# A change to a kernel

A Trainium2 kernel in raw Bass. Each change is traced through the code before it is run; then its result is given, and at the end why.

## The inputs

From the reference program:

~~~python
kernel_name = 'mk_seq_preln_d1_jaxref_r8_666f2c'
~~~

The reference program's inputs, by name, type and shape:

~~~text
L0_attn_x: float32 [4, 1024, 128]
L0_attn_q_w: float32 [128, 128]
L0_attn_k_w: float32 [128, 128]
L0_attn_v_w: float32 [128, 128]
L0_attn_o_w: float32 [128, 128]
L0_ffn_Wqkv: float32 [6, 128, 3072]
L0_ffn_q_scale: float32 [6, 64]
L0_ffn_k_scale: float32 [6, 64]
L0_ffn_Wo: float32 [6, 1024, 128]
L0_ffn_ln_g: float32 [6, 128]
L0_ffn_ln_b: float32 [6, 128]
L0_ffn_W1: float32 [6, 128, 682]
L0_ffn_b1: float32 [6, 682]
L0_ffn_W2: float32 [6, 341, 128]
L0_ffn_b2: float32 [6, 128]
~~~

## The kernel

This version passes the check below. Parts that the changes do not touch are left out, as marked.

~~~python
import numpy as np
import concourse.bass as bass
from concourse import mybir
from contextlib import ExitStack
F32 = mybir.dt.float32
F32R = mybir.dt.float32r
BF16 = mybir.dt.bfloat16
ALU = mybir.AluOpType
# ... lines 9 to 15 stand in the diff
    def __init__(self, x, wqkv, q_scale, w1, wo):
        self.B, self.L, self.D = x.shape
        self.depth = wqkv.shape[0]
        self.inner = wqkv.shape[2] // 3
# ... lines 20 to 28 left out
START = 1
# ... lines 30 to 32 left out
def inverse_root(dve, y, x, xh, t, source, floor, op, step, base):
    dve.tensor_scalar(x, source, floor, None, op).then_inc(step, 1)
    dve.wait_ge(step, START + base + 1)
    dve.tensor_scalar(y.bitcast(I32), x.bitcast(I32), -0.5, float(0x5f3759df), ALU.mult, ALU.add).then_inc(step, 1)
    dve.tensor_scalar(xh, x, -0.5, None, ALU.mult).then_inc(step, 1)
    dve.wait_ge(step, START + base + 3)
    for k in range(3):
        dve.tensor_tensor(t, y, y, ALU.mult).then_inc(step, 1)
        dve.wait_ge(step, START + base + 4 + 3 * k)
        dve.tensor_tensor(t, t, xh, ALU.mult).then_inc(step, 1)
        dve.wait_ge(step, START + base + 5 + 3 * k)
        dve.scalar_tensor_tensor(y, t, 1.5, y, ALU.add, ALU.mult).then_inc(step, 1)
        dve.wait_ge(step, START + base + 6 + 3 * k)
class TokenNorm:
    GROUP = 4
    def __init__(self, nc, ctx, name, x_all, ident, turned_ps):
        def sb(part, shape):
            return ctx.enter_context(nc.sbuf_tensor(f"{name}_{part}", shape, F32))
        self.sems = []
        def sem(part):
            self.sems.append(ctx.enter_context(nc.semaphore(f"{name}_{part}")))
            return self.sems[-1]
        n = self.GROUP
        self.x_all, self.ident, self.ps = x_all, ident, turned_ps
# ... lines 57 to 60 left out
        self.normed, self.turned = sem("normed"), sem("turned")
        self.gate = sem("gate")
    def vector(self, dve, t):
# ... lines 64 to 72 left out
        inverse_root(dve, r[:, 0, :], r[:, 1, :], r[:, 2, :], r[:, 3, :], self.mv[:, :, 1], 1e-5, ALU.add,
                     self.root_step, ROOT * t)
        dve.wait_ge(self.turned, START + t)
        for k in range(n):
            dve.tensor_scalar(self.xn[:, k, :], self.x_all[:, t * n + k, :], self.mv[:, k, 0:1],
                              r[:, 0, k:k + 1], ALU.subtract, ALU.mult).then_inc(self.normed, 1)
    def tensor(self, pe, t):
        n = self.GROUP
        pe.wait_ge(self.normed, START + n * (t + 1))
        for k in range(n):
            mm = pe.transpose(self.ps[:, k * P:(k + 1) * P], self.xn[:, k, :], self.ident[:, :])
        mm.then_inc(self.turned, 1)
def prepare(nc, g, x_all, va, ident, x, q_w, k_w, v_w, parts_d):
    B, L, D = g.B, g.L, g.D
    HA, HDA = g.a_heads, g.a_hd
    GT = 4 * P
    GROUPS = B * L // GT
    PER = L // GT
    ctx = ExitStack()
    with ctx:
        def sb(name, shape, dt=F32):
            return ctx.enter_context(nc.sbuf_tensor(name, shape, dt))
        def ps(name, shape):
            return ctx.enter_context(nc.psum_tensor(name, shape, F32))
        sems = []
        def sem(name):
            sems.append(ctx.enter_context(nc.semaphore(name)))
            return sems[-1]
# ... lines 101 to 139 left out
        def _(pe):
            pe.wait_ge(w_in, START + 48)
            with pe.Fori(0, GROUPS) as t:
# ... lines 143 to 148 left out
                for k in range(4):
                    mm = pe.matmul(p_v[:, k * P:(k + 1) * P], xnT[:, k * P:(k + 1) * P], w[:, 2, :], start=True, stop=True)
                mm.then_inc(v_done, 1)
        @block.scalar
        def _(act):
            act.wait_ge(va_pad, START + 1)
            with act.Fori(0, GROUPS) as t:
# ... lines 156 to 159 left out
                for i in range(2):
                    act.wait_ge(qk_done, START + 2 * t + i + 1)
                    act.activation(qkf[:, i, :], p_qk[:, i, :], ACT.Copy,
                                   scale=1.0 / float(np.sqrt(HDA)) if i == 0 else 1.0).then_inc(qkf_ok, 1)
# ... lines 164 to 183 left out
def hand_over(nc, g, x_all, hT, ident, x1_d):
    GT = 4 * P
    PER = g.L // GT
# ... lines 187 to 215 left out
def causal_attention(nc, g, x_all, va, ident, identb, cmask, o_w, parts_d, bias_d):
    B, L, D = g.B, g.L, g.D
    HA, HDA = g.a_heads, g.a_hd
    NB = L // P
    QUADS = HA // 4
    ROWS = 9 * HDA
    MROW = 96
# ... lines 223 to 226 left out
    with ctx:
        def sb(name, shape, dt=F32):
            return ctx.enter_context(nc.sbuf_tensor(name, shape, dt))
        def ps(name, shape):
            return ctx.enter_context(nc.psum_tensor(name, shape, F32))
        sems = []
        def sem(name):
            sems.append(ctx.enter_context(nc.semaphore(name)))
            return sems[-1]
# ... lines 236 to 254 left out
        maxed = sem("max_scores")
# ... lines 256 to 280 left out
        def _(sp):
            sp.dma_start(wo[:, :], o_w).then_inc(wo_in, 16)
            sp.wait_ge(stacks_clear, START + 1)
            def fill(b, q):
# ... lines 285 to 290 left out
                for a in range(3):
                    for c in range(3):
                        r = (a * 3 + c) * HDA
                        for i, (st, part) in enumerate(((qst, a), (kst, c))):
                            src = parts_d[b, i, part, 32 * q:32 * q + 32, :].rearrange("(h d) n -> d h n", d=HDA)
# ... lines 296 to 299 left out
            def max_rows(b, q):
                G = b * QUADS + q
                sp.wait_ge(m_step, START + 4 * (G + 1))
                for h in range(4):
                    for part in range(3):
                        dst = qst[MROW + part:MROW + part + 1, q % 2, h, :].rearrange("p (i n) -> p i n", n=P)
# ... lines 306 to 315 left out
        def _(pe):
            def max_piece(b, q, n):
# ... lines 318 to 329 left out
                mm = pe.matmul(out, qst[0:MROW, s, h, P * I:P * (I + 1)], kst[0:MROW, s, h, c0:c1],
                               start=True, stop=not diag)
                if diag:
                    mm = pe.matmul(out[:, c1 - c0 - P:c1 - c0], identb[:, :], cmask[:, :], start=False, stop=True)
# ... lines 334 to 339 left out
            def scores_t(b, q, k, h):
# ... lines 341 to 349 left out
                for J, at in PACKS[k]:
                    lo = J * P
                    while lo < L:
# ... lines 353 to 355 left out
                        mm = pe.matmul(p_exp[:, h % 2, o:o + hi - lo], kst[:, s, h, J * P:(J + 1) * P],
                                       qst[:, s, h, lo:hi], start=True, stop=not diag)
                        if diag:
                            mm = pe.matmul(p_exp[:, h % 2, o:o + P], cmask[:, :], identb[:, :],
                                           start=False, stop=True)
                        lo = hi
                mm.then_inc(st_done, 1)
            def pv(b, q, k):
# ... lines 364 to 370 left out
                for J, at in PACKS[k]:
                    for seg in range(2):
                        lo, hi = max(J * P, 512 * seg), 512 * (seg + 1)
                        if lo >= hi:
                            continue
                        for h in range(4):
                            o = at + lo - J * P
                            mm = pe.matmul(p_pv[32 * h:32 * h + HDA + 1, lo:hi], vc[:, J, 4 * q + h, :],
# ... lines 379 to 381 left out
            def turn_o(b, q):
                G = b * QUADS + q
                pe.wait_ge(ot_ok, START + G + 1)
                for i in range(NB):
                    mm = pe.transpose(p_pv[:, i * P:(i + 1) * P], ot[:, i * P:(i + 1) * P], ident[:, :])
                mm.then_inc(ot_turn, 1)
            def out_proj(b):
                pe.wait_ge(on_ok, START + QUADS * (b + 1))
                for i in range(NB):
                    mm = pe.transpose(p_pv[:, i * P:(i + 1) * P], on[:, i, :], ident[:, :])
                mm.then_inc(on_turn, 1)
                pe.wait_ge(onT_ok, START + b + 1)
                for i in range(NB):
                    mm = pe.matmul(p_pv[:, i * P:(i + 1) * P], onT[:, i * P:(i + 1) * P], wo[:, :], start=True, stop=True)
# ... lines 396 to 440 left out
        def _(dve):
            NPI = 4 * len(PIECES)
            def maxima(b, q):
# ... lines 444 to 456 left out
                dve.tensor_scalar(mrow[:, :], p_max[0:32, 0, 0:P], -1.0, None, ALU.mult).then_inc(m_read, 1)
# ... lines 458 to 465 left out
            def normalise(b, q):
                G = b * QUADS + q
                dve.wait_ge(ot_turn, START + G + 1)
                o = p_pv[:, :].rearrange("p (i h r) -> p i h r", h=4, r=32)
                dve.reciprocal(osum[:, :, :], o[:, :, :, HDA]).then_inc(o_rec, 1)
                dve.wait_ge(o_rec, START + G + 1)
                dve.wait_ge(on_turn, START + b)
                dve.tensor_tensor(on[:, :, 32 * q:32 * q + 32].rearrange("p i (h d) -> p i h d", d=HDA),
                                  o[:, :, :, 0:HDA], osum[:, :, :].unsqueeze(3).broadcast_to([P, NB, 4, HDA]),
                                  ALU.mult).then_inc(on_ok, 1)
# ... lines 476 to 479 left out
            with dve.Fori(0, B) as b:
# ... lines 481 to 484 left out
                for q in range(QUADS):
                    if q + 1 < QUADS:
# ... lines 487 to 490 left out
                dve.tensor_tensor(xb, xb, p_pv[:, :].rearrange("p (i n) -> p i n", n=P), ALU.add).then_inc(x1_ok, 1)
def deep_layers(nc, g, hT, ident, tabs, maskt, wqkv, qsc, ksc, wo, ln_g, ln_b, w1, b1, w2, b2):
    B, L, D = g.B, g.L, g.D
    NB, H, HD, CH, W, KEYS = g.blocks, g.heads, g.hd, g.chunks, g.window, g.keys
    HALF = HD // 2
    IN = g.inner
    FC = g.fchunks
# ... lines 498 to 500 left out
    PAIRS = H // 2
    QUADS = H // 4
    ctx = ExitStack()
    with ctx:
        def sb(name, shape, dt=F32):
            return ctx.enter_context(nc.sbuf_tensor(name, shape, dt))
        def ps(name, shape):
            return ctx.enter_context(nc.psum_tensor(name, shape, F32))
        sems = []
        def sem(name):
            sems.append(ctx.enter_context(nc.semaphore(name)))
            return sems[-1]
        wqkv_in = sb("wqkv_in", [P, 3 * IN])
        wqkv_hi = sb("wqkv_hi", [P, 3 * IN], F32R)
        wqkv_lo = sb("wqkv_lo", [P, 3 * IN], F32R)
        wo_in = sb("wo_in", [P, CH, D])
        wo_s = sb("wo_s", [P, CH, D])
# ... lines 518 to 524 left out
        scl_in = sb("scl_in", [P, 2, HD])
        rot = sb("rot", [P, 2, 2, NB, HD])
        xs_hi = sb("xs_hi", [P, L], F32R)
# ... lines 528 to 542 stand in the diff
        pr = sb("pr", [P, H, KEYS])
        nmax = sb("nmax", [P, H])
        psumr = sb("psumr", [P, H])
        rsum = sb("rsum", [P, H])
        pT = sb("pT", [P, H, P])
        pTp = sb("pTp", [P, H, W])
        oT = sb("oT", [P, CH, P])
# ... lines 550 to 560 left out
        pq = ps("pq", [P, 2, 2, 512])
        psc = ps("psc", [P, 2, 512])
        ptr = ps("ptr", [P, 2, 512])
# ... lines 564 to 570 left out
        xs_sem = sem("xs_split")
        proj = sem("projected")
        squared = sem("squared")
# ... lines 574 to 582 stand in the diff
        kcopy = sem("k_prev_copied")
        scored = sem("scored")
        maxed = sem("maxed")
# ... lines 586 to 591 left out
        o_ok = sem("o_ready")
        wod = sem("wo_done")
        resid = sem("attn_residual")
# ... lines 595 to 617 left out
        def _(sp):
            sp.wait_ge(pads, START + 1)
            with sp.Fori(0, g.depth) as l:
# ... lines 621 to 623 left out
                for s in range(2):
# ... lines 625 to 629 left out
                    for c in range(FC):
                        m = min(P, F - c * P)
                        sp.dma_start(vec_in[0:m, s * FC + c:s * FC + c + 1],
                                     b1v[l, s, c * P:c * P + m].unsqueeze(1)).then_inc(w_in, 16)
# ... lines 634 to 636 left out
                for i, t in enumerate((ln_g, ln_b, b2)):
                    sp.dma_start(vec_in[:, 2 * FC + i:2 * FC + i + 1], t[l].unsqueeze(1)).then_inc(w_in, 16)
                for i, t in enumerate((qsc, ksc)):
                    sp.dma_start(scl_in[:, i, :], t[l].partition_broadcast(P)).then_inc(w_in, 16)
        @block.tensor
# ... lines 642 to 667 stand in the diff
                        pe.wait_ge(evac, START + 8 * G + t - 1)
                    else:
# ... lines 670 to 684 stand in the diff
                for h in range(2):
                    if j == 0:
                        rhs = kT[:, p, W:W + P]
                        out = psc[:, p % 2, h * 256 + W:h * 256 + KEYS]
                    else:
                        rhs = kT[:, p, k0:k0 + KEYS]
                        out = psc[:, p % 2, h * 256:h * 256 + KEYS]
                    mm = pe.matmul(out, qTz[:, p, h, :], rhs, start=True, stop=True)
                mm.then_inc(scored, 1)
            def turn_p(n, j, q):
                G = n * NB + j
                pe.wait_ge(scaled, START + QUADS * G + q + 1)
                pe.wait_ge(evac, START + 8 * G + 4 + q - 1)
                for i in range(4):
                    mm = pe.transpose(ptr[:, q % 2, i * P:(i + 1) * P], pr[:, 4 * q + i, W:KEYS], ident[:, :])
                mm.then_inc(turned, 1)
            def values(n, j, q):
                G = n * NB + j
# ... lines 703 to 717 stand in the diff
                                       start=False, stop=True)
                if q % 2:
                    mm.then_inc(pvd, 1)
            def out_proj(n, j):
                G = n * NB + j
# ... lines 723 to 735 stand in the diff
                pe.matmul(pq[:, 0, 0, :], ones[:, :], fs[:, t * GT:(t + 1) * GT], start=True, stop=True).then_inc(f_mean, 1)
                pe.wait_ge(f_sq, START + M + 1)
                for k in range(GT // P):
                    mm = pe.matmul(pq[:, 0, 1, k:k + 1], csq[:, k * P:(k + 1) * P], ones[:, 0:1], start=True, stop=True)
                mm.then_inc(f_var, 1)
                pe.wait_ge(f_rstd, START + M + 1)
                pe.matmul(pq[:, 0, 1, :], one[:, :], rstd[:, :], start=True, stop=True).then_inc(f_spread, 1)
                pe.wait_ge(f_lo, START + M + 1)
                for c in range(FC):
                    for s in (1, 0):
                        out = pq[:, (c + 1) % 2, 1 - s, :]
# ... lines 747 to 753 left out
                pe.wait_ge(resid, START + (n + 1) * NB)
                pe.wait_ge(f_res, START + M)
                for c in range(FC):
                    pe.wait_ge(f_u, START + FC * M + c + 1)
                    mm = pe.matmul(psc[:, 1, :], w2_s[:, c, :], u[:, c, :], start=(c == 0), stop=(c == FC - 1))
                mm.then_inc(f_out, 1)
            pe.wait_ge(pads, START + 1)
            with pe.Fori(0, g.depth) as l:
                pe.wait_ge(w_dve, START + 5 * (l + 1))
                pe.wait_ge(w_pool, START + POOL_STEPS * (l + 1))
                pe.sem_inc(pe_gate, 1)
# ... lines 765 to 791 stand in the diff
        def _(act):
# ... lines 793 to 810 stand in the diff
                    if part == 0:
                        act.activation(qTz[0:64, 4 * half:4 * half + 4, 0, :], src[0:64], ACT.Copy)
                        op = act.activation(qTz[64:P, 4 * half:4 * half + 4, 1, :], src[64:P], ACT.Copy)
                    else:
                        o = W + (j % 2) * P
                        op = act.activation(kT[:, 4 * half:4 * half + 4, o:o + P], src, ACT.Copy)
                    op.then_inc(evac, 1)
                    if t == 1 and j % 2 == 0 and j > 0:
                        act.wait_ge(evac, START + 8 * G)
# ... lines 820 to 832 stand in the diff
                act.wait_ge(turned, START + 8 * G + 5 + q)
                act.activation(pT[:, 4 * q:4 * q + 4, :].rearrange("p h n -> p (h n)"), ptr[:, q % 2, :],
                               ACT.Copy).then_inc(evac, 1)
# ... lines 836 to 842 stand in the diff
                act.wait_ge(f_cen, START + M + 1)
                act.activation(csq[:, :], cen[:, :], ACT.Square).then_inc(f_sq, 1)
                act.wait_ge(f_xn, START + M + 1)
                act.activation(xg[:, :], xn[:, :], ACT.Identity, bias=vec[:, 2 * FC + 1:2 * FC + 2],
                               scale=vec[:, 2 * FC:2 * FC + 1]).then_inc(f_xg, 1)
                for c in range(FC):
                    act.wait_ge(f_gate, START + FC * M + c + 1)
                    act.activation(gl[:, c, :], pq[:, (c + 1) % 2, 0, :], ACT.Gelu,
                                   bias=vec[:, FC + c:FC + c + 1]).then_inc(f_gelu, 1)
            act.wait_ge(pads, START + 1)
            with act.Fori(0, g.depth) as l:
# ... lines 854 to 880 stand in the diff
        def _(dve):
            def sums(n, j, part):
                G = n * NB + j
                dve.wait_ge(squared, START + 2 * G + part + 1)
                dve.tensor_reduce(ss[:, part, :], sq[:, part, :].rearrange("p (h d) -> p h d", d=HD), X, ALU.add)\
                    .then_inc(summed, 1)
# ... lines 887 to 912 stand in the diff
                k0 = W if j == 0 else 0
                dve.sem_inc(dve_gate, 1)
                for h in range(2):
                    op = dve.tensor_tensor_reduce(pr[:, 2 * p + h, k0:KEYS], psc[:, p % 2, h * 256 + k0:h * 256 + KEYS],
# ... lines 917 to 922 stand in the diff
                if q == 0:
                    dve.wait_ge(scaled, START + QUADS * G)
                dve.reciprocal(rsum[:, 4 * q:4 * q + 4], psumr[:, 4 * q:4 * q + 4]).then_inc(recip, 1)
            def prev_turn(n, j, q):
                G = n * NB + j
                dve.wait_ge(scaled, START + QUADS * G + q + 1)
                if q == 0:
                    dve.wait_ge(pvd, START + 2 * G)
                dve.transpose(pTp[P - W:P, 4 * q:4 * q + 4, :], pr[0:W, 4 * q:4 * q + 4, 0:W]).then_inc(pprev, 1)
            def residual(n, b, j):
# ... lines 933 to 939 stand in the diff
                for s in range(2):
                    lo, off = 64 * s, 1 - s
                    dve.tensor_copy(xs_hi[lo:lo + 64, :], hT[lo:lo + 64, b, off:off + L]).then_inc(xs_sem, 1)
                dve.wait_ge(xs_sem, START + 4 * n + 2)
                for s in range(2):
                    lo, off = 64 * s, 1 - s
                    dve.tensor_tensor(xs_lo[lo:lo + 64, :], hT[lo:lo + 64, b, off:off + L],
                                      xs_hi[lo:lo + 64, :].bitcast(F32), ALU.subtract).then_inc(xs_sem, 1)
            def mlp(n, b, t):
# ... lines 949 to 951 left out
                dve.tensor_tensor(cen[:, :], fs[:, tok], pq[:, 0, 0, :], ALU.subtract).then_inc(f_cen, 1)
                dve.wait_ge(f_var, START + M + 1)
                inverse_root(dve, mroot[:, 0, :], mroot[:, 1, :], mroot[:, 2, :], mroot[:, 3, :],
                             pq[:, 0, 1, 0:GT // P], 1e-5, ALU.add, root_step, ROOT * M)
                for k in range(GT // P):
                    op = dve.tensor_scalar(rstd[:, k * P:(k + 1) * P], ident[:, :], mroot[:, 0, k:k + 1], None, ALU.mult)
# ... lines 958 to 961 left out
                dve.tensor_tensor(xn[:, :], cen[:, :], pq[:, 0, 1, :], ALU.mult).then_inc(f_xn, 1)
# ... lines 963 to 966 left out
                for c in range(FC):
                    dve.wait_ge(f_a, START + FC * M + c + 1)
                    dve.wait_ge(f_gelu, START + FC * M + c + 1)
                    dve.scalar_tensor_tensor(u[:, c, :], pq[:, (c + 1) % 2, 1, :], vec[:, c:c + 1], gl[:, c, :],
                                             ALU.add, ALU.mult).then_inc(f_u, 1)
                dve.wait_ge(f_out, START + M + 1)
                h = hT[:, b, 1 + t * GT:1 + (t + 1) * GT]
                dve.scalar_tensor_tensor(h, psc[:, 1, :], vec[:, 2 * FC + 2:2 * FC + 3], h,
                                         ALU.add, ALU.add).then_inc(f_res, 1)
# ... lines 976 to 984 left out
            with dve.Fori(0, g.depth) as l:
# ... lines 986 to 995 left out
                dve.sem_inc(w_used, 1)
                dve.wait_ge(w_pool, START + POOL_STEPS * (l + 1))
                dve.sem_inc(dve_gate, 1)
# ... lines 999 to 1037 stand in the diff
                    dve.tensor_copy(fs[64:P, :], hT[64:P, b, 0:L]).then_inc(fsh, 1)
                    for t in range(NG):
                        mlp(n, b, t)
        @block.gpsimd
        def _(pool):
            start_all(pool, sems)
            def scale_p(n, j, q):
                G = n * NB + j
                pool.wait_ge(recip, START + QUADS * G + q + 1)
                pool.wait_ge(exped, START + PAIRS * G + 2 * q + 2)
                k0 = W if j == 0 else 0
# ... lines 1049 to 1064 stand in the diff
                pool.wait_ge(f_out, START + NG * B * l)
                pool.wait_ge(rotated, START + 2 * NB * B * l)
                for i in range(2):
                    s = scl_in[:, i, :].rearrange("p (s d) -> p s d", s=2)
                    pool.tensor_tensor(rot[:, i, 0, :, :], tabs[:, i, 0, :, :],
                                       scl_in[:, i, :].unsqueeze(1).broadcast_to([P, NB, HD]),
                                       ALU.mult).then_inc(w_pool, 1)
                    for a in range(2):
                        o = slice(a * HALF, (a + 1) * HALF)
                        pool.tensor_tensor(rot[:, i, 1, :, o], tabs[:, i, 1, :, o],
                                           s[:, 1 - a, :].unsqueeze(1).broadcast_to([P, NB, HALF]),
                                           ALU.mult).then_inc(w_pool, 1)
                pool.tensor_copy(wo_s[:, :, :], wo_in[:, :, :]).then_inc(w_pool, 1)
                pool.tensor_copy(w2_s[:, :, :], w2_in[:, :, :]).then_inc(w_pool, 1)
                pool.wait_ge(w_pool, START + POOL_STEPS * (l + 1))
# ... lines 1080 to 1096 stand in the diff
    GROUPS = g.B * PER
    ctx = ExitStack()
    with ctx:
        x1 = ctx.enter_context(nc.sbuf_tensor("x1_back", [P, GROUPS, GT], F32))
        p_out = ctx.enter_context(nc.psum_tensor("p_out", [P, 2, GT], F32))
        loaded = ctx.enter_context(nc.semaphore("x1_loaded"))
        turned = ctx.enter_context(nc.semaphore("h_turned"))
        summed = ctx.enter_context(nc.semaphore("out_summed"))
# ... lines 1105 to 1107 left out
        def _(sp):
            sp.dma_start(x1[:, :, :].rearrange("p g n -> p (g n)"), x1_d.rearrange("p k d -> p (k d)")).then_inc(loaded, 16)
            for t in range(GROUPS):
                b, h = t // PER, t % PER
                sp.wait_ge(summed, t + 1)
# ... lines 1113 to 1116 left out
        def _(pe):
            for t in range(GROUPS):
                if t >= 2:
                    pe.wait_ge(summed, t - 1)
                for k in range(4):
                    o = 1 + (t % PER) * GT + k * P
                    mm = pe.transpose(p_out[:, t % 2, k * P:(k + 1) * P], hT[:, t // PER, o:o + P], ident[:, :])
                mm.then_inc(turned, 1)
        @block.vector
        def _(dve):
            dve.wait_ge(loaded, 16)
            for t in range(GROUPS):
                dve.wait_ge(turned, t + 1)
                dve.tensor_tensor(x1[:, t, :], x1[:, t, :], p_out[:, t % 2, :], ALU.add).then_inc(summed, 1)
def build(nc, x, q_w, k_w, v_w, o_w, wqkv, qsc, ksc, wo, ln_g, ln_b, w1, b1, w2, b2,
          identity, identity_b, causal, bias, window_mask, rotary, out):
    g = Geometry(x, wqkv, qsc, w1, wo)
    parts_d = nc.dram_tensor("qk_parts", [g.B, 2, 3, g.D, g.L], BF16, kind="Internal").ap()
    x1_d = nc.dram_tensor("x1_kept", [P, g.B * g.blocks, g.D], F32, kind="Internal").ap()
    ctx = ExitStack()
    with ctx:
        def sb(name, shape, dt=F32):
            return ctx.enter_context(nc.sbuf_tensor(name, shape, dt))
        hT = sb("h_t", [P, g.B, 1 + g.L])
        ident = sb("ident", [P, P])
# ... lines 1142 to 1145 left out
        with nc.Block() as block:
            @block.sync
            def _(sp):
                for dst, src in ((ident, identity), (identb, identity_b), (cmask, causal), (maskt, window_mask)):
                    sp.dma_start(dst[:, :], src).then_inc(consts, 16)
                sp.wait_ge(consts, 64)
        with ExitStack() as first:
            x_all = first.enter_context(nc.sbuf_tensor("x_all", [P, g.B * g.blocks, g.D], F32))
            va = first.enter_context(nc.sbuf_tensor("v_all", [P, g.B * g.blocks, g.a_heads, g.a_hd + 1], F32))
            prepare(nc, g, x_all, va, ident, x, q_w, k_w, v_w, parts_d)
            causal_attention(nc, g, x_all, va, ident, identb, cmask, o_w, parts_d, bias)
            hand_over(nc, g, x_all, hT, ident, x1_d)
        with ExitStack() as second:
# ... lines 1159 to 1165 left out
            deep_layers(nc, g, hT, ident, tabs, maskt, wqkv, qsc, ksc, wo, ln_g, ln_b, w1, b1, w2, b2)
# ... lines 1167 to 1188 left out
def _rotary(length, hd, window, qk_scale):
# ... lines 1190 to 1194 left out
    scale = np.tile(base[None, :] ** ((t - length // 2) / (window // 2))[:, None], (1, 2))
# ... lines 1196 to 1229 left out
~~~

## The check

Each version is built for the chip and then run in the instruction-level simulator with its race detector on. The run must end, and the outputs must be finite and agree with the reference within bounds. A version can fail by a data race, a semaphore race, a deadlock, NaN or inf, wrong values, a read of memory that it has not written, or a refusal by the build. The simulator fills memory that was never written with NaN and refuses most reads of bytes that still belong to an earlier tile.

## Change 1, to the kernel above

~~~diff
--- before.py
+++ after.py
@@ -9,7 +9,7 @@
 ACT = mybir.ActivationFunctionType
 X = mybir.AxisListType.X
 P = 128
-MASKED = -1e37
+MASKED = -1e26
 ROOT = 12
 I32 = mybir.dt.int32
 class Geometry:
@@ -528,15 +528,17 @@
         xs_lo = sb("xs_lo", [P, L], F32R)
         sq = sb("sq", [P, 2, IN])
         ss = sb("ss", [P, 2, H])
-        rn = sb("rn", [P, 2, H])
+        rn = sb("rn", [P, 2, 2, H])
+        nrq = sb("nrq", [P, 2, H])
+        bias = sb("bias", [P, H])
         nx = sb("nx", [P, 2, H])
         nxh = sb("nxh", [P, 2, H])
         nt = sb("nt", [P, 2, H])
         mroot = sb("mroot", [P, 4, GT // P])
         one = sb("one", [P, P])
-        qk = sb("qk", [P, 2, IN])
-        qkc = sb("qkc", [P, 2, IN])
-        qks = sb("qks", [P, 2, IN])
+        byc = sb("byc", [P, 2, IN])
+        bys = sb("bys", [P, 2, IN])
+        qkr = sb("qkr", [P, 2, IN])
         v_s = sb("v_s", [P, 3, IN])
         qTz = sb("qTz", [P, CH, 2, P])
         kT = sb("kT", [P, CH, W + 2 * P])
@@ -574,9 +576,9 @@
         summed = sem("squares_summed")
         norm_step = sem("norm_step")
         root_step = sem("mlp_root_step")
-        normed = sem("normed")
-        cosd = sem("cos_done")
-        sind = sem("sin_done")
+        rot_mul = sem("rotary_products")
+        added = sem("k_added")
+        biased = sem("bias_ready")
         rotated = sem("rotated")
         turned = sem("turned")
         evac = sem("turn_evac")
@@ -642,26 +644,24 @@
         def _(pe):
             def project(n, j, part):
                 G = n * NB + j
-                bank = part % 2
-                if part == 0:
+                if part == 0 and j > 2:
+                    pe.wait_ge(resid, START + n * NB + j - 2)
+                if part == 1:
                     pe.wait_ge(v_ok, START + G)
-                if part == 1:
-                    pe.wait_ge(normed, START + 2 * G)
-                    pe.wait_ge(squared, START + 2 * G)
                 if part == 2:
-                    pe.wait_ge(normed, START + 2 * G + 1)
-                    pe.wait_ge(squared, START + 2 * G + 1)
+                    pe.wait_ge(rot_mul, START + 2 * G + 2)
+                    pe.wait_ge(squared, START + 2 * G + 2)
                 tok = slice(j * P, (j + 1) * P)
                 for c in range(IN // 512):
                     col = slice(part * IN + c * 512, part * IN + (c + 1) * 512)
-                    out = pq[:, bank, c, :]
+                    out = pq[:, min(part, 1), c, :]
                     pe.matmul(out, xs_hi[:, tok], wqkv_hi[:, col], start=True, stop=False)
                     pe.matmul(out, xs_hi[:, tok], wqkv_lo[:, col], start=False, stop=False)
                     mm = pe.matmul(out, xs_lo[:, tok], wqkv_hi[:, col], start=False, stop=True)
                 mm.then_inc(proj, 1)
-            def turn_qk(n, j):
-                G = n * NB + j
-                for t in range(4):
+            def turn_qk(n, j, which):
+                G = n * NB + j
+                for t in which:
                     part, half = t // 2, t % 2
                     pe.wait_ge(rotated, START + 2 * G + part + 1)
                     if t >= 2:
@@ -670,15 +670,14 @@
                         pe.wait_ge(evac, START + 8 * G)
                     for c in range(4):
                         s = (half * 4 + c) * P
-                        mm = pe.transpose(ptr[:, t % 2, c * P:(c + 1) * P], qkc[:, part, s:s + P], ident[:, :])
+                        mm = pe.transpose(ptr[:, t % 2, c * P:(c + 1) * P], qkr[:, part, s:s + P], ident[:, :])
                     mm.then_inc(turned, 1)
             def scores(n, j, p):
                 G = n * NB + j
                 if p == 0:
                     pe.wait_ge(evac, START + 8 * G + 4)
                     pe.wait_ge(kcopy, START + n * (NB // 2 - 1) + j // 2)
-                    pe.wait_ge(resid, START + G)
-                    pe.wait_ge(o_ok, START + 2 * G)
+                    pe.wait_ge(maxed, START + PAIRS * G)
                 if p >= 2:
                     pe.wait_ge(maxed, START + PAIRS * G + p - 1)
                 k0 = (j % 2) * P
@@ -703,15 +702,16 @@
                 pe.wait_ge(evac, START + 8 * G + 5 + q)
                 if q == 0:
                     pe.wait_ge(v_ok, START + G + 1)
-                if q % 2 == 0:
-                    pe.wait_ge(maxed, START + PAIRS * G + PAIRS - 1 + q // 2)
+                if q == 0 and j + 2 < NB:
+                    pe.wait_ge(rot_mul, START + 2 * G + 5)
+                    pe.wait_ge(squared, START + 2 * G + 5)
                 if j > 0:
                     pe.wait_ge(pprev, START + n * (QUADS * (NB - 1)) + QUADS * (j - 1) + q + 1)
                 for i in range(4):
                     h = 4 * q + i
                     lo = 64 * (h % 2)
                     c = h // 2 % 4
-                    out = psc[lo:lo + 64, q // 2, c * P:(c + 1) * P]
+                    out = pq[lo:lo + 64, 0, q // 2, c * P:(c + 1) * P]
                     mm = pe.matmul(out, v_s[:, j % 3, h * HD:(h + 1) * HD], pT[:, h, :], start=True, stop=(j == 0))
                     if j > 0:
                         mm = pe.matmul(out[:, 0:W], v_s[:, (j - 1) % 3, h * HD:(h + 1) * HD], pTp[:, h, :],
@@ -723,13 +723,13 @@
                 for c in range(CH):
                     if c % 4 == 0:
                         pe.wait_ge(o_ok, START + 2 * G + 1 + c // 4)
-                    mm = pe.matmul(psc[:, 0, 0:P], wo_s[:, c, :], oT[:, c, :], start=(c == 0), stop=(c == CH - 1))
+                    mm = pe.matmul(pq[:, 0, 0, 0:P], wo_s[:, c, :], oT[:, c, :], start=(c == 0), stop=(c == CH - 1))
                 mm.then_inc(wod, 1)
             def mlp(n, t):
                 M = n * NG + t
                 if t == 0:
                     pe.wait_ge(v_ok, START + (n + 1) * NB)
-                    pe.wait_ge(normed, START + 2 * NB * (n + 1))
+                    pe.wait_ge(resid, START + (n + 1) * NB)
                 else:
                     pe.wait_ge(f_u, START + FC * M)
                 pe.wait_ge(fsh, START + n + 1)
@@ -765,27 +765,27 @@
                 with pe.Fori(0, B) as b:
                     n = l * B + b
                     pe.wait_ge(xs_sem, START + 4 * n + 4)
-                    for i in range(NB + 1):
-                        if i < NB:
-                            project(n, i, 0)
+                    for i in range(-1, NB + 1):
+                        if i + 1 < NB:
+                            project(n, i + 1, 0)
+                            project(n, i + 1, 1)
                         if i >= 1:
-                            turn_qk(n, i - 1)
-                            for p in range(4):
-                                scores(n, i - 1, p)
-                        if i < NB:
-                            project(n, i, 1)
+                            turn_p(n, i - 1, 0)
+                            for q in range(1, QUADS):
+                                turn_p(n, i - 1, q)
+                                values(n, i - 1, q - 1)
+                            values(n, i - 1, QUADS - 1)
+                        if 0 <= i < NB:
+                            turn_qk(n, i, (0, 1))
                         if i >= 1:
-                            for p in range(4, 8):
-                                scores(n, i - 1, p)
-                        if i < NB:
-                            project(n, i, 2)
-                        if i >= 1:
-                            for q in range(QUADS):
-                                turn_p(n, i - 1, q)
-                                if q:
-                                    values(n, i - 1, q - 1)
-                            values(n, i - 1, QUADS - 1)
                             out_proj(n, i - 1)
+                        if 0 <= i < NB:
+                            turn_qk(n, i, (2, 3))
+                        if i + 1 < NB:
+                            project(n, i + 1, 2)
+                        if 0 <= i < NB:
+                            for p in range(PAIRS):
+                                scores(n, i, p)
                     for t in range(NG):
                         mlp(n, t)
         @block.scalar
@@ -793,18 +793,17 @@
             def square(n, j, part):
                 G = n * NB + j
                 act.wait_ge(proj, START + 3 * G + part + 1)
-                if part == 0:
-                    act.wait_ge(summed, START + 2 * G)
+                act.wait_ge(summed, START + 2 * G)
                 act.activation(sq[:, part, :], pq[:, part, :, :].rearrange("p a n -> p (a n)"),
                                ACT.Square).then_inc(squared, 1)
             def keep_v(n, j):
                 G = n * NB + j
                 act.wait_ge(proj, START + 3 * G + 3)
-                act.activation(v_s[:, j % 3, :], pq[:, 0, :, :].rearrange("p a n -> p (a n)"),
+                act.activation(v_s[:, j % 3, :], pq[:, 1, :, :].rearrange("p a n -> p (a n)"),
                                ACT.Copy).then_inc(v_ok, 1)
-            def keep_qk(n, j):
-                G = n * NB + j
-                for t in range(4):
+            def keep_qk(n, j, which):
+                G = n * NB + j
+                for t in which:
                     part, half = t // 2, t % 2
                     act.wait_ge(turned, START + 8 * G + t + 1)
                     src = ptr[:, t % 2, :].rearrange("p (c n) -> p c n", c=4)
@@ -820,13 +819,13 @@
                         act.activation(kT[:, :, 0:W], kT[:, :, 2 * P:2 * P + W], ACT.Copy).then_inc(kcopy, 1)
             def exps(n, j, p):
                 G = n * NB + j
-                act.wait_ge(maxed, START + PAIRS * G + p + 1)
+                act.wait_ge(biased, START + PAIRS * G + p + 1)
                 if p == 0:
                     act.wait_ge(recip, START + QUADS * G)
                 k0 = W if j == 0 else 0
                 for h in (2 * p, 2 * p + 1):
-                    op = act.activation(pr[:, h, k0:KEYS], pr[:, h, k0:KEYS], ACT.Exp, bias=nmax[:, h:h + 1],
-                                        scale=-1.0, accum_out=psumr[:, h:h + 1])
+                    op = act.activation(pr[:, h, k0:KEYS], pr[:, h, k0:KEYS], ACT.Exp, bias=bias[:, h:h + 1],
+                                        scale=nrq[:, j % 2, h:h + 1], accum_out=psumr[:, h:h + 1])
                 op.then_inc(exped, 1)
             def keep_p(n, j, q):
                 G = n * NB + j
@@ -836,7 +835,7 @@
             def keep_o(n, j, c):
                 G = n * NB + j
                 act.wait_ge(pvd, START + 2 * G + c + 1)
-                act.activation(oT[:, 4 * c:4 * c + 4, :].rearrange("p h n -> p (h n)"), psc[:, c, :],
+                act.activation(oT[:, 4 * c:4 * c + 4, :].rearrange("p h n -> p (h n)"), pq[:, 0, c, :],
                                ACT.Copy).then_inc(o_ok, 1)
             def mlp(n, t):
                 M = n * NG + t
@@ -854,27 +853,26 @@
                 act.wait_ge(w_dve, START + 5 * (l + 1))
                 with act.Fori(0, B) as b:
                     n = l * B + b
-                    for i in range(NB + 1):
+                    for i in range(-1, NB + 1):
+                        if i + 1 < NB:
+                            square(n, i + 1, 0)
                         if i >= 1:
-                            keep_qk(n, i - 1)
-                        if i < NB:
-                            square(n, i, 0)
+                            keep_p(n, i - 1, 0)
+                            keep_p(n, i - 1, 1)
+                        if i + 1 < NB:
+                            square(n, i + 1, 1)
                         if i >= 1:
-                            for p in range(4):
-                                exps(n, i - 1, p)
-                        if i < NB:
-                            square(n, i, 1)
-                        if i >= 1:
-                            for p in range(4, 8):
-                                exps(n, i - 1, p)
-                        if i < NB:
-                            keep_v(n, i)
-                        if i >= 1:
-                            for q in range(QUADS):
-                                keep_p(n, i - 1, q)
-                                if q == 2:
-                                    keep_o(n, i - 1, 0)
+                            keep_p(n, i - 1, 2)
+                            keep_o(n, i - 1, 0)
+                            keep_p(n, i - 1, 3)
                             keep_o(n, i - 1, 1)
+                        if 0 <= i < NB:
+                            keep_qk(n, i, range(4))
+                        if i + 1 < NB:
+                            keep_v(n, i + 1)
+                        if 0 <= i < NB:
+                            for p in range(PAIRS):
+                                exps(n, i, p)
                     for t in range(NG):
                         mlp(n, t)
         @block.vector
@@ -887,26 +885,23 @@
             def norms(n, j):
                 G = n * NB + j
                 dve.wait_ge(summed, START + 2 * G + 2)
-                flat = [t[:, :, :].rearrange("p a h -> p (a h)") for t in (rn, nx, nxh, nt, ss)]
-                inverse_root(dve, *flat, 1e-24, ALU.max, norm_step, ROOT * G)
-            def norm(n, j, part):
-                G = n * NB + j
-                dve.wait_ge(sind, START + 2 * G + part - 1 + 0) if part else dve.wait_ge(sind, START + 2 * G)
-                dve.tensor_tensor(qk[:, part, :].rearrange("p (h d) -> p h d", d=HD),
+                flat = [t.rearrange("p a h -> p (a h)") for t in (rn[:, j % 2, :, :], nx[:, :, :], nxh[:, :, :],
+                                                                  nt[:, :, :], ss[:, :, :])]
+                inverse_root(dve, *flat, 1e-24, ALU.max, norm_step, (ROOT + 1) * G)
+                dve.tensor_scalar(nrq[:, j % 2, :], rn[:, j % 2, 0, :], -1.0, None, ALU.mult).then_inc(norm_step, 1)
+            def rotary_products(n, j, part):
+                G = n * NB + j
+                dve.wait_ge(squared, START + 2 * G + part + 1)
+                dve.wait_ge(rotated, START + 2 * G)
+                src = pq[:, part, :, :].rearrange("p a (h s d) -> p (a h) s d", s=2, d=HALF)
+                dst = bys[:, part, :].rearrange("p (h s d) -> p h s d", s=2, d=HALF)
+                for s in range(2):
+                    t = rot[:, part, 1, j, s * HALF:(s + 1) * HALF].unsqueeze(1).broadcast_to([P, H, HALF])
+                    dve.tensor_tensor(dst[:, :, s, :], src[:, :, 1 - s, :], t, ALU.mult)
+                dve.tensor_tensor(byc[:, part, :].rearrange("p (h d) -> p h d", d=HD),
                                   pq[:, part, :, :].rearrange("p a (h d) -> p (a h) d", d=HD),
-                                  rn[:, part, :].unsqueeze(2).broadcast_to([P, H, HD]), ALU.mult).then_inc(normed, 1)
-            def times_cos(n, j, part):
-                G = n * NB + j
-                dve.wait_ge(normed, START + 2 * G + part + 1)
-                dve.wait_ge(turned, START + 8 * G - 8 + 2 * (part + 1)) if j > 0 else None
-                dve.tensor_tensor(qkc[:, part, :].rearrange("p (h d) -> p h d", d=HD),
-                                  qk[:, part, :].rearrange("p (h d) -> p h d", d=HD),
-                                  rot[:, part, 0, j, :].unsqueeze(1).broadcast_to([P, H, HD]), ALU.mult).then_inc(cosd, 1)
-            def add_sin(n, j, part):
-                G = n * NB + j
-                dve.wait_ge(cosd, START + 2 * G + part + 1)
-                dve.wait_ge(sind, START + 2 * G + part + 1)
-                dve.tensor_tensor(qkc[:, part, :], qkc[:, part, :], qks[:, part, :], ALU.add).then_inc(rotated, 1)
+                                  rot[:, part, 0, j, :].unsqueeze(1).broadcast_to([P, H, HD]),
+                                  ALU.mult).then_inc(rot_mul, 1)
             def smax(n, j, p):
                 G = n * NB + j
                 dve.wait_ge(scored, START + PAIRS * G + p + 1)
@@ -917,6 +912,10 @@
                                                   maskt[:, k0:KEYS], -1.0, 3e38, ALU.add, ALU.min,
                                                   nmax[:, 2 * p + h:2 * p + h + 1])
                 op.then_inc(maxed, 1)
+                dve.wait_ge(maxed, START + PAIRS * G + p + 1)
+                dve.wait_ge(norm_step, START + (ROOT + 1) * (G + 1))
+                dve.tensor_tensor(bias[:, 2 * p:2 * p + 2], nmax[:, 2 * p:2 * p + 2],
+                                  rn[:, j % 2, 0, 2 * p:2 * p + 2], ALU.mult).then_inc(biased, 1)
             def reciprocal(n, j, q):
                 G = n * NB + j
                 dve.wait_ge(exped, START + PAIRS * G + 2 * q + 2)
@@ -933,7 +932,7 @@
                 G = n * NB + j
                 dve.wait_ge(wod, START + G + 1)
                 dve.tensor_tensor(hT[:, b, 1 + j * P:1 + (j + 1) * P], hT[:, b, 1 + j * P:1 + (j + 1) * P],
-                                  psc[:, 0, 0:P], ALU.add).then_inc(resid, 1)
+                                  pq[:, 0, 0, 0:P], ALU.add).then_inc(resid, 1)
             def shifted(n, b):
                 dve.wait_ge(f_res, START + NG * n)
                 dve.sem_inc(dve_gate, 1)
@@ -999,39 +998,27 @@
                 with dve.Fori(0, B) as b:
                     n = l * B + b
                     shifted(n, b)
-                    for i in range(NB + 1):
+                    for i in range(-1, NB + 1):
                         if i >= 1:
-                            for p in range(4):
-                                smax(n, i - 1, p)
-                        if i < NB:
-                            sums(n, i, 0)
-                        if i >= 1:
-                            for p in range(4, 8):
-                                smax(n, i - 1, p)
-                            for q in range(2):
-                                reciprocal(n, i - 1, q)
-                        if i < NB:
-                            sums(n, i, 1)
-                            norms(n, i)
-                            norm(n, i, 0)
-                            norm(n, i, 1)
-                        if i >= 1:
-                            for q in range(2, QUADS):
-                                reciprocal(n, i - 1, q)
-                            if i - 1 > 0:
-                                for q in range(2):
-                                    prev_turn(n, i - 1, q)
-                        if i < NB:
-                            times_cos(n, i, 0)
+                            reciprocal(n, i - 1, 2)
+                            reciprocal(n, i - 1, 3)
+                        if i + 1 < NB:
+                            rotary_products(n, i + 1, 0)
+                            rotary_products(n, i + 1, 1)
                         if i - 1 > 0:
-                            for q in range(2, QUADS):
+                            for q in range(QUADS):
                                 prev_turn(n, i - 1, q)
-                        if i < NB:
-                            add_sin(n, i, 0)
-                            times_cos(n, i, 1)
-                            add_sin(n, i, 1)
+                        if i + 1 < NB:
+                            sums(n, i + 1, 0)
+                            sums(n, i + 1, 1)
+                            norms(n, i + 1)
                         if i >= 1:
                             residual(n, b, i - 1)
+                        if 0 <= i < NB:
+                            for p in range(PAIRS):
+                                smax(n, i, p)
+                            reciprocal(n, i, 0)
+                            reciprocal(n, i, 1)
                     dve.wait_ge(resid, START + (n + 1) * NB)
                     dve.sem_inc(dve_gate, 1)
                     dve.tensor_copy(fs[0:64, :], hT[0:64, b, 1:1 + L])
@@ -1049,16 +1036,24 @@
                 v = pr[:, 4 * q:4 * q + 4, k0:KEYS]
                 pool.tensor_tensor(v, v, rsum[:, 4 * q:4 * q + 4].unsqueeze(2).broadcast_to([P, 4, KEYS - k0]),
                                    ALU.mult).then_inc(scaled, 1)
-            def times_sin(n, j, part):
-                G = n * NB + j
-                pool.wait_ge(normed, START + 2 * G + part + 1)
-                pool.wait_ge(rotated, START + 2 * G + part - 1) if part else pool.wait_ge(rotated, START + 2 * G)
-                src = qk[:, part, :].rearrange("p (h s d) -> p h s d", s=2, d=HALF)
-                dst = qks[:, part, :].rearrange("p (h s d) -> p h s d", s=2, d=HALF)
-                for s in range(2):
-                    t = rot[:, part, 1, j, s * HALF:(s + 1) * HALF].unsqueeze(1).broadcast_to([P, H, HALF])
-                    op = pool.tensor_tensor(dst[:, :, s, :], src[:, :, 1 - s, :], t, ALU.mult)
-                op.then_inc(sind, 1)
+            def rotate_q(n, j):
+                G = n * NB + j
+                pool.wait_ge(rot_mul, START + 2 * G + 1)
+                if j > 0:
+                    pool.wait_ge(turned, START + 8 * (G - 1) + 2)
+                pool.tensor_tensor(qkr[:, 0, :], byc[:, 0, :], bys[:, 0, :], ALU.add).then_inc(rotated, 1)
+            def rotate_k(n, j):
+                G = n * NB + j
+                pool.wait_ge(rot_mul, START + 2 * G + 2)
+                pool.tensor_tensor(byc[:, 1, :], byc[:, 1, :], bys[:, 1, :], ALU.add).then_inc(added, 1)
+                pool.wait_ge(added, START + G + 1)
+                pool.wait_ge(norm_step, START + (ROOT + 1) * (G + 1))
+                if j > 0:
+                    pool.wait_ge(turned, START + 8 * (G - 1) + 4)
+                pool.tensor_tensor(qkr[:, 1, :].rearrange("p (h d) -> p h d", d=HD),
+                                   byc[:, 1, :].rearrange("p (h d) -> p h d", d=HD),
+                                   rn[:, j % 2, 1, :].unsqueeze(2).broadcast_to([P, H, HD]),
+                                   ALU.mult).then_inc(rotated, 1)
             pool.wait_ge(pads, START + 1)
             with pool.Fori(0, g.depth) as l:
                 pool.wait_ge(w_in, START + 16 * LOADS * (l + 1))
@@ -1080,17 +1075,13 @@
                 pool.sem_inc(w_used, 1)
                 with pool.Fori(0, B) as b:
                     n = l * B + b
-                    for i in range(NB + 1):
-                        if i < NB:
-                            times_sin(n, i, 0)
+                    for i in range(-1, NB + 1):
                         if i >= 1:
-                            for q in range(2):
+                            for q in range(QUADS):
                                 scale_p(n, i - 1, q)
-                        if i < NB:
-                            times_sin(n, i, 1)
-                        if i >= 1:
-                            for q in range(2, QUADS):
-                                scale_p(n, i - 1, q)
+                        if i + 1 < NB:
+                            rotate_q(n, i + 1)
+                            rotate_k(n, i + 1)
 def finish(nc, g, hT, ident, x1_d, out):
     GT = 4 * P
     PER = g.L // GT
~~~

### Trace

1. Hunks in order.
   - `MASKED` goes from -1e37 to -1e26.
   - `rn` gains a slot axis. `nrq` and `bias` are new. `qk/qkc/qks` become `byc/bys/qkr`.
   - Semaphores `normed/cosd/sind` become `rot_mul/added/biased`.
   - PE: `project` puts part 0 in pq pair 0 and parts 1 and 2 in pair 1. `values` and `out_proj` move from `psc` to pq pair 0. `scores` drops its waits on `resid` and `o_ok`. The loop runs from -1.
   - ACT: `square`, `keep_v`, `exps` (scale `nrq`, bias `bias`), `keep_o` and the order change.
   - DVE: `norms` and `rotary_products` change, `smax` gains a bias product, `residual` reads pq, and the order changes.
   - Pool: `rotate_q` and `rotate_k` replace `times_sin`.

2. Arithmetic. `smax` leaves pr = -(s+m) and nmax = min(pr). The exponential becomes exp(-rn·pr + rn·nmax) = exp(rn(s+m-max)). Queries sit on partitions in both `psc` and `rn`, so `nrq[:, j % 2, h:h + 1]` is the right [P,1] operand, which ScalarE accepts as a scale. k is rotated and then multiplied by `rn[:, j % 2, 1, :]`; a per-head factor commutes with rotation. Can the mask overflow? The floor 1e-24 bounds rn near 1e12, and 1e12·1e26 = 1e38 is below the fp32 limit of about 3.4e38. With ordinary norms a masked key still gives exp of a huge negative number, which is 0. The causal part uses a constant of its own, also finite in bf16.

3. `norms` step count. `inverse_root` increments 1+2+9 = 12 times and the `nrq` op makes 13. The base is `(ROOT + 1) * G`, and its closing wait at base+12 precedes the read of `rn` for `nrq`. Readers wait for 13(G+1). Exact.

4. `rn`/`nrq` slots. DVE trip i runs `norms(i+1)` before `smax(i)`. For i=1, norms(2) writes slot 0 and smax(1) reads slot 1. Could slot 0 still be needed by exps(0) or rotate_k(0)? `reciprocal(n, i - 1, 3)` waits for exped 8 of block 0, and `rotary_products(2)` waits for `rotated` at START+4, so both readers are finished.

5. Pair 0 at the start. Trip -1: P0(0), P1(0), P2(0). Trip 0: P0(1) has no wait of its own, but P2(0) already waited for rot_mul and squared at START+2, so square(0,0) and rotary(0,0) are over. Trip 1: P0(2) is covered by P2(1). No out_proj has happened yet.

6. `values` into pair 0. On trip 1, values(0,0) follows P0(2), whose readers are square(2,0) and rotary(2,0). Block 2 part 0 is count 5, and the code waits for `2 * G + 5` on both semaphores with G=0. On trip 3, P0(4) waits for resid 2, which covers residual(1), the last read of pq[:,0,0] before it. Good in the middle.

7. Last trips of `values`. For j = NB-2 and NB-1 the rot_mul wait is absent. Could values(NB-2) overwrite out_proj(NB-3) before residual reads it? DVE trip NB-2 runs residual(NB-3) before smax(NB-2), and scores(NB-2, 2) waits for maxed PAIRS·G+1. VectorE is strict FIFO in the Trainium skill's TensorE page, so that increment follows the residual. PE issues values(NB-2) after those scores. values(NB-1) is covered the same way on trip NB-1.

8. Within one block: values q=0,1 fill bank (0,0) and q=2,3 fill (0,1). keep_o(0) reads (0,0) while PE may write (0,1): different banks. out_proj writes (0,0) after `o_ok` 2G+1, while keep_o(1) reads (0,1). Disjoint. No bank is shared by two engines at once.

9. Pair 1. P1(j) waits for v_ok G, so keep_v(j-1) has read. P2(j) waits for squared and rot_mul 2G+2. `rotary_products` waits for `squared` on the same part, so ACT and DVE do not read one bank together.

10. `turned` and `evac` counts. PE order is turn_qk(i), then turn_p(i) on trip i+1, then turn_qk(i+1): 1..4, 5..8, 9... ACT trip i does keep_p(i-1) and then keep_qk(i), the same sequence. turn_p(q=0) waits for evac 8G+3, which frees ptr bank 0 after t=2. Consistent.

11. Is there a cycle on trip i? PE: P0, P1, turn_p0, turn_p1, values0. values0 needs pprev(i-1,0), which DVE issues after rotary(i+1,1), which needs square(i+1,1), which ACT issues after keep_p(i-1,1). That needs only turn_p1, already ahead of values0. turn_p needs scale_p, first in Pool's trip, fed by recip 0,1 from the previous DVE trip and 2,3 at the head of this one. turn_qk(i) needs rotate(i), made in Pool trip i-1. rotate_k(i) needs norms(i), also trip i-1, and turn_qk(i-1,3). residual(i-1) needs out_proj, behind turn_qk(i,0..1) only. keep_v(i+1) precedes exps(i), and P2(i+1) precedes scores(i). No ring closes.

12. Last trips: at i = NB-1 there is no P(i+1), and PE does turn_qk(NB-1) and scores(NB-1). At i = NB, turn_p, values and out_proj finish. DVE waits for resid (n+1)·NB, and PE mlp waits for the same value and for v_ok, so pq and `psc[:,1]` are free.

13. Other reuse. v_s slot (i+1)%3 equals (i-2)%3, read by values(i-1); keep_v(i+1) waits for P2(i+1), issued after those values, and matmuls complete in order. keep_qk(i) overwrites kT and qTz after turn_qk(i), behind scores(i-1) on PE. pTp: prev_turn waits for pvd 2G. `bias`, `pr`: smax(i) follows reciprocal(i-1,3), and `scored` follows turn_p(i-1).

14. Pool. bys and byc are written in one FIFO, and `rot_mul` is on the last. DVE rewrites them after `rotated` 2G. rotate_k works in place on byc, then waits for `added` G+1 before reading it. qkr[:,0] waits for turned 8(G-1)+2 and qkr[:,1] for +4. For j=0 of a later batch, rot_mul depends on a projection issued after the old transposes. `rot` is rewritten only after all `rotated` of the layer.

15. Legality. Pool operands are all SBUF; DVE products read one PSUM input and `rot` from SBUF. (a h) merges, since 8·64 = 512. SBUF grows by about 320 bytes per partition. Scores in psc: p=0 waits for maxed PAIRS·G, and p≥2 for p-1. Any clash of the SBUF name "bias" with another tensor lies in lines left out.

16. Weighing. No fault was found. The riskiest new access is values(NB-2) on pq[:,0,0] after residual(NB-3), closed by `pe.wait_ge(maxed, START + PAIRS * G + p - 1)` together with the DVE order. The forecast is a pass, with residual risk in the reordering and in hidden lines.

Verdict before the run: it passes the check (chance of passing: 84 in 100).

### Result

The version passed the check.

## Why change 1 passed

A near version failed with a data race:

~~~text
PsumBankConflict: PSUM bank conflict (core 0): Activation READ(pq) and the earlier DVE READ(pq) both use PSUM bank 0, partitions 0-31, and nothing orders them: the earlier instruction is DVE instruction #1375 and engine Activation is only synchronized with DVE instructions through #1374.
Prior Instruction I-7012 : DVE TensorTensor wait:S[rotated]>=R[DVE_tmp_7009] out=[dt.float32@bys_set:[[2048, 128], [64, 16], [1, 32]]] in=[dt.float32@pq_set+32:[[2048, 128], [64, 16], [1, 32]], dt.float32@rot_set+512:[[2048, 128], [0, 16], [1, 32]]] op=AluOpType.mult 
[cut]
~~~

From that version to this one:

~~~diff
--- before.py
+++ after.py
@@ -645,6 +645,6 @@
             def project(n, j, part):
                 G = n * NB + j
-                if part == 0 and j > 0:
-                    pe.wait_ge(resid, START + G - 1)
+                if part == 0 and j > 2:
+                    pe.wait_ge(resid, START + n * NB + j - 2)
                 if part == 1:
                     pe.wait_ge(v_ok, START + G)
@@ -892,5 +892,5 @@
             def rotary_products(n, j, part):
                 G = n * NB + j
-                dve.wait_ge(proj, START + 3 * G + part + 1)
+                dve.wait_ge(squared, START + 2 * G + part + 1)
                 dve.wait_ge(rotated, START + 2 * G)
                 src = pq[:, part, :, :].rearrange("p a (h s d) -> p (a h) s d", s=2, d=HALF)
~~~

The easiest place to break is the shared read of `pq`. `square` on ScalarE and `rotary_products` on VectorE both read `pq[:, part, :, :]` after the same projection. Two reads look harmless, but the PSUM skill page counts reads against reads on one bank and quadrant as a collision, and the simulator's message reports one too.

The line that keeps this right is `dve.wait_ge(squared, START + 2 * G + part + 1)`. `squared` is incremented by the square of that same part, so VectorE starts only after ScalarE has finished.

The near version had `dve.wait_ge(proj, START + 3 * G + part + 1)` there, the threshold on which `square` itself waits, so both readers were released together. Its message names a VectorE TensorTensor with output `bys_set` and input `pq_set+32`, the first sine product of part 0, against an Activation READ of `pq` in bank 0. That read is likely `square(…, 0)`; the cut text does not name it.

The other hunk between the two versions does not concern this message. In the near version `project(n, 2, 0)` waits for `resid` at `START + G - 1`, which needs residual(0), while `out_proj(n, 0)` stands later in the same PE trip. By the code that wait could never be met; the run stopped at the race and does not show it.

Later readers and writers are closed too. `project` part 2 waits for `rot_mul` and `squared` at `2 * G + 2`, and `values` at q = 0 waits for both at `2 * G + 5` while block j + 2 exists. The last two blocks rest on `maxed` and VectorE order.

On a chip. No chip run of this version is shown, and a pass in the simulator leaves that open.

The trace in hindsight. The forecast was right. Step 9 decided it: it names the `squared` wait as what keeps ScalarE and VectorE off one bank, which is the near version's fault. Recounted: 12 + 1 = 13 norm steps; block 2 part 0 is count 5; `evac` 8G + 3 is t = 2 on `ptr` bank 0; SBUF growth is 128 + 128 + 64 = 320 bytes with 16 heads. Step 16 calls `values(NB-2)` the riskiest access; its closure holds, but the near run shows the shared read breaking. Step 15 left the name "bias" to unprinted lines, and the pass settles that for the build. Step 2's bf16 remark on the causal mask rests on lines left out; the check's inputs raised no failure there.

To carry over. When a change makes a second engine read the result of the same matmul directly in a PSUM bank, check that one reader is ordered after the other, as here by waiting for the other reader's semaphore, since waiting for that matmul alone releases both into the same bank and quadrant.
